# Moving the streamed kernel-block loads from the SP queue to the ACT queue, with the weight loads reordered on SP

A Trainium2 kernel in raw Bass, reviewed for correctness before it was run.

## The reference

~~~python
import numpy as np
import jax
import jax.numpy as jnp
def _softmax(x, axis=-1):
    return jax.nn.softmax(x, axis=axis)
def _gelu(x):
    return jax.nn.gelu(x, approximate=True)
def _silu(x):
    return jax.nn.silu(x)
def _sigmoid(x):
    return jax.nn.sigmoid(x)
def _layernorm(x, axis=-1, eps=1e-05):
    m = jnp.mean(x, axis=axis, keepdims=True)
    v = jnp.var(x, axis=axis, keepdims=True)
    return (x - m) / jnp.sqrt(v + eps)
def _scatter_add(tgt, idx, src, axis=0):
    return tgt.at[idx].add(src)
def _segment_sum(src, seg, n):
    return jax.ops.segment_sum(src, seg, n)
kernel_name = 'mk_dlrm_tower_d1_rec_r8_60fe41'
def setup_inputs(seed: int=0):
    np.random.seed(seed)
    _w = jnp.asarray
    def _rec_inputs():
        import jax
        import jax.numpy as jnp
        _tk = jax.random.key(seed)
        dense_ctx = jax.random.normal(jax.random.fold_in(_tk, 190), (512, 16), jnp.float32)
        ids = jnp.stack([jax.random.randint(jax.random.fold_in(_tk, 200 + f), (512,), 0, v, jnp.int32) for f, v in enumerate([12500, 12500, 12500, 125000, 1000, 12500, 1250, 1000, 1250, 1250, 12500, 1000, 1250, 125000, 125000, 1000, 1000, 12500, 12500, 1000, 12500, 1000, 1250, 1000, 1250, 1250, 1250, 1000, 1000, 1250, 1000, 1000])], axis=1)
        tbl_0 = 0.05 * jax.random.normal(jax.random.fold_in(_tk, 500 + 0), (12500, 64), jnp.float32)
        tbl_1 = 0.05 * jax.random.normal(jax.random.fold_in(_tk, 500 + 1), (12500, 64), jnp.float32)
        tbl_2 = 0.05 * jax.random.normal(jax.random.fold_in(_tk, 500 + 2), (12500, 64), jnp.float32)
        tbl_3 = 0.05 * jax.random.normal(jax.random.fold_in(_tk, 500 + 3), (125000, 64), jnp.float32)
        tbl_4 = 0.05 * jax.random.normal(jax.random.fold_in(_tk, 500 + 4), (1000, 64), jnp.float32)
        tbl_5 = 0.05 * jax.random.normal(jax.random.fold_in(_tk, 500 + 5), (12500, 64), jnp.float32)
        tbl_6 = 0.05 * jax.random.normal(jax.random.fold_in(_tk, 500 + 6), (1250, 64), jnp.float32)
        tbl_7 = 0.05 * jax.random.normal(jax.random.fold_in(_tk, 500 + 7), (1000, 64), jnp.float32)
        tbl_8 = 0.05 * jax.random.normal(jax.random.fold_in(_tk, 500 + 8), (1250, 64), jnp.float32)
        tbl_9 = 0.05 * jax.random.normal(jax.random.fold_in(_tk, 500 + 9), (1250, 64), jnp.float32)
        tbl_10 = 0.05 * jax.random.normal(jax.random.fold_in(_tk, 500 + 10), (12500, 64), jnp.float32)
        tbl_11 = 0.05 * jax.random.normal(jax.random.fold_in(_tk, 500 + 11), (1000, 64), jnp.float32)
        tbl_12 = 0.05 * jax.random.normal(jax.random.fold_in(_tk, 500 + 12), (1250, 64), jnp.float32)
        tbl_13 = 0.05 * jax.random.normal(jax.random.fold_in(_tk, 500 + 13), (125000, 64), jnp.float32)
        tbl_14 = 0.05 * jax.random.normal(jax.random.fold_in(_tk, 500 + 14), (125000, 64), jnp.float32)
        tbl_15 = 0.05 * jax.random.normal(jax.random.fold_in(_tk, 500 + 15), (1000, 64), jnp.float32)
        tbl_16 = 0.05 * jax.random.normal(jax.random.fold_in(_tk, 500 + 16), (1000, 64), jnp.float32)
        tbl_17 = 0.05 * jax.random.normal(jax.random.fold_in(_tk, 500 + 17), (12500, 64), jnp.float32)
        tbl_18 = 0.05 * jax.random.normal(jax.random.fold_in(_tk, 500 + 18), (12500, 64), jnp.float32)
        tbl_19 = 0.05 * jax.random.normal(jax.random.fold_in(_tk, 500 + 19), (1000, 64), jnp.float32)
        tbl_20 = 0.05 * jax.random.normal(jax.random.fold_in(_tk, 500 + 20), (12500, 64), jnp.float32)
        tbl_21 = 0.05 * jax.random.normal(jax.random.fold_in(_tk, 500 + 21), (1000, 64), jnp.float32)
        tbl_22 = 0.05 * jax.random.normal(jax.random.fold_in(_tk, 500 + 22), (1250, 64), jnp.float32)
        tbl_23 = 0.05 * jax.random.normal(jax.random.fold_in(_tk, 500 + 23), (1000, 64), jnp.float32)
        tbl_24 = 0.05 * jax.random.normal(jax.random.fold_in(_tk, 500 + 24), (1250, 64), jnp.float32)
        tbl_25 = 0.05 * jax.random.normal(jax.random.fold_in(_tk, 500 + 25), (1250, 64), jnp.float32)
        tbl_26 = 0.05 * jax.random.normal(jax.random.fold_in(_tk, 500 + 26), (1250, 64), jnp.float32)
        tbl_27 = 0.05 * jax.random.normal(jax.random.fold_in(_tk, 500 + 27), (1000, 64), jnp.float32)
        tbl_28 = 0.05 * jax.random.normal(jax.random.fold_in(_tk, 500 + 28), (1000, 64), jnp.float32)
        tbl_29 = 0.05 * jax.random.normal(jax.random.fold_in(_tk, 500 + 29), (1250, 64), jnp.float32)
        tbl_30 = 0.05 * jax.random.normal(jax.random.fold_in(_tk, 500 + 30), (1000, 64), jnp.float32)
        tbl_31 = 0.05 * jax.random.normal(jax.random.fold_in(_tk, 500 + 31), (1000, 64), jnp.float32)
        _rk = jax.random.fold_in(_tk, 7)
        W_top1 = 0.0606339 * jax.random.normal(jax.random.fold_in(_tk, 801), (272, 512), jnp.float32)
        W_top2 = 0.0441942 * jax.random.normal(jax.random.fold_in(_tk, 802), (512, 256), jnp.float32)
        W_top3 = 0.0625 * jax.random.normal(jax.random.fold_in(_tk, 803), (256, 1), jnp.float32)
        b_top1 = jnp.zeros((512,), jnp.float32)
        b_top2 = jnp.zeros((256,), jnp.float32)
        return (dense_ctx, ids, tbl_0, tbl_1, tbl_2, tbl_3, tbl_4, tbl_5, tbl_6, tbl_7, tbl_8, tbl_9, tbl_10, tbl_11, tbl_12, tbl_13, tbl_14, tbl_15, tbl_16, tbl_17, tbl_18, tbl_19, tbl_20, tbl_21, tbl_22, tbl_23, tbl_24, tbl_25, tbl_26, tbl_27, tbl_28, tbl_29, tbl_30, tbl_31, W_top1, b_top1, W_top2, b_top2, W_top3)
    dense_ctx, ids, tbl_0, tbl_1, tbl_2, tbl_3, tbl_4, tbl_5, tbl_6, tbl_7, tbl_8, tbl_9, tbl_10, tbl_11, tbl_12, tbl_13, tbl_14, tbl_15, tbl_16, tbl_17, tbl_18, tbl_19, tbl_20, tbl_21, tbl_22, tbl_23, tbl_24, tbl_25, tbl_26, tbl_27, tbl_28, tbl_29, tbl_30, tbl_31, W_top1, b_top1, W_top2, b_top2, W_top3 = _rec_inputs()
    def _L0_rec_setup():
        import jax, jax.numpy as jnp
        import numpy as np
        EMB_DIM = 64
        NUM_FIELDS = 32
        NUM_PAIRS = NUM_FIELDS * (NUM_FIELDS - 1) // 2
        D1 = 256
        BATCH = 256
        key = jax.random.key(seed)
        k1, k2, k3 = jax.random.split(key, 3)
        feat_emb = jax.random.normal(k1, (BATCH, NUM_FIELDS, EMB_DIM), dtype=jnp.float32)
        lim_k = float(np.sqrt(6.0 / (EMB_DIM + EMB_DIM)))
        kernel = jax.random.uniform(k2, (EMB_DIM, NUM_PAIRS, EMB_DIM), minval=-lim_k, maxval=lim_k, dtype=jnp.float32)
        lim_w = float(np.sqrt(6.0 / (NUM_PAIRS + D1)))
        W = jax.random.uniform(k3, (D1, NUM_PAIRS), minval=-lim_w, maxval=lim_w, dtype=jnp.float32)
        b = jnp.zeros((D1,), dtype=jnp.float32)
        return {'feat_emb': feat_emb, 'kernel': kernel, 'W': W, 'b': b}
    _L0_rec_all = _L0_rec_setup()
    _L0_rec_in = {k: v for k, v in _L0_rec_all.items() if k in ('kernel', 'W', 'b')}
    del _L0_rec_all
    return {'dense_ctx': dense_ctx, 'ids': ids, 'tbl_0': tbl_0, 'tbl_1': tbl_1, 'tbl_2': tbl_2, 'tbl_3': tbl_3, 'tbl_4': tbl_4, 'tbl_5': tbl_5, 'tbl_6': tbl_6, 'tbl_7': tbl_7, 'tbl_8': tbl_8, 'tbl_9': tbl_9, 'tbl_10': tbl_10, 'tbl_11': tbl_11, 'tbl_12': tbl_12, 'tbl_13': tbl_13, 'tbl_14': tbl_14, 'tbl_15': tbl_15, 'tbl_16': tbl_16, 'tbl_17': tbl_17, 'tbl_18': tbl_18, 'tbl_19': tbl_19, 'tbl_20': tbl_20, 'tbl_21': tbl_21, 'tbl_22': tbl_22, 'tbl_23': tbl_23, 'tbl_24': tbl_24, 'tbl_25': tbl_25, 'tbl_26': tbl_26, 'tbl_27': tbl_27, 'tbl_28': tbl_28, 'tbl_29': tbl_29, 'tbl_30': tbl_30, 'tbl_31': tbl_31, 'W_top1': W_top1, 'b_top1': b_top1, 'W_top2': W_top2, 'b_top2': b_top2, 'W_top3': W_top3, 'L0_rec_kernel': _L0_rec_in['kernel'], 'L0_rec_W': _L0_rec_in['W'], 'L0_rec_b': _L0_rec_in['b']}
def reference(dense_ctx, ids, tbl_0, tbl_1, tbl_2, tbl_3, tbl_4, tbl_5, tbl_6, tbl_7, tbl_8, tbl_9, tbl_10, tbl_11, tbl_12, tbl_13, tbl_14, tbl_15, tbl_16, tbl_17, tbl_18, tbl_19, tbl_20, tbl_21, tbl_22, tbl_23, tbl_24, tbl_25, tbl_26, tbl_27, tbl_28, tbl_29, tbl_30, tbl_31, W_top1, b_top1, W_top2, b_top2, W_top3, L0_rec_kernel, L0_rec_W, L0_rec_b):
    import jax
    import jax.numpy as jnp
    def _L0_rec_ref(feat_emb, kernel, W, b):
        import jax, jax.numpy as jnp
        import numpy as np
        EMB_DIM = 64
        NUM_FIELDS = 32
        NUM_PAIRS = NUM_FIELDS * (NUM_FIELDS - 1) // 2
        D1 = 256
        BATCH = 256
        num_fields = feat_emb.shape[1]
        rows, cols = np.triu_indices(num_fields, k=1)
        p = feat_emb[:, rows, :]
        q = feat_emb[:, cols, :]
        pij = jnp.einsum('bpe,dpe,bpd->bp', p, kernel, q)
        return pij @ W.T + b
    e = jnp.stack([tbl_0[ids[:, 0]], tbl_1[ids[:, 1]], tbl_2[ids[:, 2]], tbl_3[ids[:, 3]], tbl_4[ids[:, 4]], tbl_5[ids[:, 5]], tbl_6[ids[:, 6]], tbl_7[ids[:, 7]], tbl_8[ids[:, 8]], tbl_9[ids[:, 9]], tbl_10[ids[:, 10]], tbl_11[ids[:, 11]], tbl_12[ids[:, 12]], tbl_13[ids[:, 13]], tbl_14[ids[:, 14]], tbl_15[ids[:, 15]], tbl_16[ids[:, 16]], tbl_17[ids[:, 17]], tbl_18[ids[:, 18]], tbl_19[ids[:, 19]], tbl_20[ids[:, 20]], tbl_21[ids[:, 21]], tbl_22[ids[:, 22]], tbl_23[ids[:, 23]], tbl_24[ids[:, 24]], tbl_25[ids[:, 25]], tbl_26[ids[:, 26]], tbl_27[ids[:, 27]], tbl_28[ids[:, 28]], tbl_29[ids[:, 29]], tbl_30[ids[:, 30]], tbl_31[ids[:, 31]]], axis=1)
    z = _L0_rec_ref(e, L0_rec_kernel, L0_rec_W, L0_rec_b)
    z = z.reshape(z.shape[0], -1)
    h = jnp.concatenate([z, dense_ctx], axis=1)
    h = jnp.maximum(h @ W_top1 + b_top1, 0.0)
    h = jnp.maximum(h @ W_top2 + b_top2, 0.0)
    y = h @ W_top3
    return y
_drawn_inputs = setup_inputs
def setup_inputs(seed=0):
    import zlib
    import numpy as np
    out = dict(_drawn_inputs(seed))
    spreads = {'b_top1': (0.0, 0.1), 'b_top2': (0.0, 0.1), 'L0_rec_b': (0.0, 0.1)}
    factors = {'tbl_0': 3.303,
     'tbl_1': 3.068,
     'tbl_2': 3.264,
     'tbl_3': 3.445,
     'tbl_4': 3.634,
     'tbl_5': 3.196,
     'tbl_6': 3.033,
     'tbl_7': 3.08,
     'tbl_8': 3.29,
     'tbl_9': 2.954,
     'tbl_10': 3.424,
     'tbl_11': 3.242,
     'tbl_12': 3.258,
     'tbl_13': 3.309,
     'tbl_14': 3.125,
     'tbl_15': 3.443,
     'tbl_16': 3.553,
     'tbl_17': 3.222,
     'tbl_18': 3.258,
     'tbl_19': 2.949,
     'tbl_20': 3.085,
     'tbl_21': 3.588,
     'tbl_22': 3.633,
     'tbl_23': 3.117,
     'tbl_24': 3.357,
     'tbl_25': 3.181,
     'tbl_26': 3.339,
     'tbl_27': 3.3,
     'tbl_28': 3.416,
     'tbl_29': 3.548,
     'tbl_30': 3.248,
     'tbl_31': 3.337}
    for name, (base, spread) in spreads.items():
        noise = np.random.default_rng([zlib.crc32(name.encode()), seed]).standard_normal(out[name].shape)
        drawn = base * np.exp(spread * noise) if base else spread * noise
        out[name] = jnp.asarray(drawn.astype(out[name].dtype))
    for name, factor in factors.items():
        out[name] = (out[name] * factor).astype(out[name].dtype)
    return out
~~~

## The kernel before

This version deadlocked:

~~~text
DeadlockException: Deadlock detected!
simulate(): machine quiescent with 14 timeline(s) still parked — deadlock:
  core 0 I-1066: parked on SemWait { wait: SyncWait { sync_type: semaphore, id: 150, ant_name: Some("rows_doubled0"), wait_mode: sem_ge_reg, wait_value: None, wait_reg: Some("PE_tmp_1062") }, receive_overhead_ns: 12 }
  core 0 I-2253: parked on SemWait { wait: SyncWait { sync_type: semaphore, id: 152, ant_name: Some("t_ready"), wait_mode: sem_ge_reg, wait_value: None, wait_reg: Some("DVE_tmp_2249") }, receive_overhead_ns: 11 }
  core 0 I-344: parked on SemWait { wait: SyncWait { sync_type: semaphore, id: 153, ant_name: Some("product_ready"), wait_mode: sem_ge_reg, wait_value: None, wait_reg: Some("Pool_tmp_341") }, receive_overhead_ns: 35 }
  core 0 I-3583: parked on DeviceAcquire { device: Engine { engine: Activation, component: WAIT_STAGE }, role: OTHER, parts: DeviceParts { mask: 65535, mode: 0 } }
  core 0 I-3583: parked on SemWait { wait: SyncWait { sync_type: semaphore, id: 153, ant_name: Some("product_ready"), wait_mode: sem_ge_reg, wait_value: None, wait_reg: Some("Activation_tmp_3580") }, receive_overhead_ns: 8 }
  core 0 I-3584: parked on DeviceAcquire { device: Engine { engine: Activation, component: WAIT_STAGE }, role: OTHER, parts: DeviceParts { mask: 65535, mode: 0 } }
  core 0 I-3585: parked on DeviceAcquire { device: Engine { engine: Activation, component: WAIT_STAGE }, role: OTHER, parts: DeviceParts { mask: 65535, mode: 0 } }
[cut]
~~~

~~~python
from contextlib import ExitStack
import concourse.bass as bass
from concourse import mybir
FIELDS, DIM = 32, 64
PAIRS = FIELDS * (FIELDS - 1) // 2
PAIR_SPLIT = 4
PBLOCK = PAIRS // PAIR_SPLIT
BATCH, ROWS = 512, 128
TILES = BATCH // ROWS
STEPS = TILES // 2
D1, CTX, H1, H2 = 256, 16, 512, 256
SPLIT_FROM = 20
PREPS = FIELDS // 2
WHOLE_PREPS = SPLIT_FROM // 2
SLOT_PREPS = (PREPS - WHOLE_PREPS) // 2
ACT_SHARE = 0.42
POOL_UNITS = (20, 23, 26, 29, 32, 35, 38, 41)
POOL_LEVELS = (32, 16, 8)
POOL_LAG = 5
KCHUNK = 32 * DIM
RAW_BUFFERS = 3
def first_column(j):
    return (j // 2) * (j // 2 - 1) * DIM if j % 2 == 0 else (j // 2) ** 2 * DIM
def first_split_column(j):
    return (j * (j - 1) - SPLIT_FROM * (SPLIT_FROM - 1)) // 2 * DIM
KCOLS = first_column(SPLIT_FROM + 1)
KCHUNKS = -(-KCOLS // KCHUNK)
SPLIT_COLS = first_split_column(FIELDS)
def cut_units():
    units = []
    for j in range(1, FIELDS):
        parts = 1 if j <= 16 else 2 if j < FIELDS - 2 else 3
        edges = [j * c // parts for c in range(parts + 1)]
        units += [(j, a, b - a) for a, b in zip(edges, edges[1:])]
    return units
UNITS_OF = cut_units()
UNITS = len(UNITS_OF)
SEED = 2 * UNITS
T_BUFFERS = 3
PRODUCT_BUFFERS = 6
assert UNITS % T_BUFFERS == 0 and UNITS % PRODUCT_BUFFERS == 0
TAIL_STAGES = 5
TAIL_AFTER = (14, 20, 26, 32, 38)
def act_pairs(u):
    return 0 if u in POOL_UNITS else max(1, round(UNITS_OF[u][2] * ACT_SHARE))
def sums_behind(u):
    own = [u - 1] if u > 1 and u - 1 not in POOL_UNITS else []
    pooled = [u - POOL_LAG] if u - POOL_LAG in POOL_UNITS else []
    return own + pooled + ([u] if u == UNITS - 1 else [])
DVE_ORDER = [v for u in range(UNITS) for v in sums_behind(u)]
ACT_ORDER = [u for u in range(UNITS) if u not in POOL_UNITS]
assert sorted(DVE_ORDER) == list(range(1, UNITS)) and POOL_LAG < PRODUCT_BUFFERS
def summed(order, u):
    if u < 0:
        return summed(order, u + UNITS) - len(order)
    while u >= 0 and u not in order:
        u -= 1
    return order.index(u) + 1 if u >= 0 else 0
def prep_begun_by(u):
    prep = UNITS_OF[u][0] // 2
    return prep if u == 0 or UNITS_OF[u - 1][0] // 2 != prep else None
def last_unit(prep):
    return max(u for u, (j, *_) in enumerate(UNITS_OF) if j // 2 <= prep)
def slot_free(prep):
    if prep in (0, 1):
        return last_unit(WHOLE_PREPS - 2 + prep) + 1 - UNITS
    if prep in (WHOLE_PREPS, WHOLE_PREPS + 1):
        return last_unit(PREPS - 2 + prep - WHOLE_PREPS) + 1 - UNITS
    return last_unit(prep - 2) + 1
SPLIT_BEFORE = {6 + 2 * (j - SPLIT_FROM): j for j in range(SPLIT_FROM, FIELDS)}
def build(nc, tables, ids, k_cols, k_twice, w_pairs, b_pairs, ctx_t, w1, b1, w2, b2, w3, y):
    f32, f32r, i32 = mybir.dt.float32, mybir.dt.float32r, mybir.dt.int32
    ALU, ACT, AX = mybir.AluOpType, mybir.ActivationFunctionType, mybir.AxisListType
    ctx = ExitStack()
    with ctx:
        def sb(name, shape, dt=f32):
            return ctx.enter_context(nc.sbuf_tensor(name, shape, dt))
        def sem(name):
            return ctx.enter_context(nc.semaphore(name))
        k_sb = sb("k_sb", [128, KCOLS])
        ids_sb = sb("ids_sb", [ROWS, TILES + 1, FIELDS], i32)
        rows_id = [sb(f"rows_id{h}", [ROWS, FIELDS], i32) for h in range(2)]
        emb = [sb(f"emb{h}", [ROWS, FIELDS * DIM]) for h in range(2)]
        emb_parts = [[sb(f"emb_parts{s}{p}", [128, 2, ROWS], f32r) for p in range(2)] for s in range(2)]
        k_raw = [sb(f"k_raw{r}", [128, (FIELDS - 1) * DIM]) for r in range(RAW_BUFFERS)]
        k_split = sb("k_split", [128, SPLIT_COLS], f32r)
        emb_t = [[sb(f"emb_t{s}{p}", [128, ROWS]) for p in range(2)] for s in range(2)]
        product = [sb(f"product{g}", [ROWS, 16, DIM]) for g in range(PRODUCT_BUFFERS)]
        pij = [sb(f"pij{h}", [ROWS, PAIRS]) for h in range(2)]
        pij_t = sb("pij_t", [PBLOCK, PAIR_SPLIT, ROWS])
        z_t = sb("z_t", [128, D1 // 128, ROWS])
        h1_t = sb("h1_t", [128, H1 // 128, ROWS])
        h2_t = sb("h2_t", [128, H2 // 128, ROWS])
        y_row = sb("y_row", [1, ROWS + BATCH])
        ident = sb("ident", [128, 128])
        w_pairs_sb = sb("w_pairs_sb", [PBLOCK, PAIR_SPLIT, D1])
        b_pairs_sb = sb("b_pairs_sb", [128, D1 // 128])
        ctx_sb = sb("ctx_sb", [CTX, ROWS + BATCH])
        w1z_sb = sb("w1z_sb", [128, D1 // 128, H1])
        w1c_sb = sb("w1c_sb", [CTX, H1])
        b1_sb = sb("b1_sb", [128, H1 // 128])
        w2_sb = sb("w2_sb", [128, H1 // 128, H2])
        b2_sb = sb("b2_sb", [128, H2 // 128])
        w3_sb = sb("w3_sb", [128, H2 // 128])
        t_ps = [ctx.enter_context(nc.psum_tensor(f"t_ps{p}", [ROWS, 16, DIM], f32))
                for p in range(T_BUFFERS)]
        emb_ps = ctx.enter_context(nc.psum_tensor("emb_ps", [128, 512], f32))
        tail_ps = ctx.enter_context(nc.psum_tensor("tail_ps", [128, 512], f32))
        ids_loaded = sem("ids_loaded")
        ids_copied = sem("ids_copied")
        gathered = [[sem(f"gathered{h}_{m}") for m in range(FIELDS // 2)] for h in range(2)]
        k_loaded = [sem(f"k_loaded{c}") for c in range(KCHUNKS)]
        raw_loaded = [sem(f"raw_loaded{r}") for r in range(RAW_BUFFERS)]
        k_hi_ready = sem("k_hi_ready")
        k_split_ready = sem("k_split_ready")
        emb_hi_ready = sem("emb_hi_ready")
        pool_added = sem("pool_added")
        weights_loaded = sem("weights_loaded")
        zeroed = sem("zeroed")
        ident_ready = sem("ident_ready")
        emb_in_psum = sem("emb_in_psum")
        emb_copied = sem("emb_copied")
        rows_doubled = [sem(f"rows_doubled{s}") for s in range(2)]
        t_ready = sem("t_ready")
        product_ready = sem("product_ready")
        act_summed = sem("act_summed")
        dve_summed = sem("dve_summed")
        tail_mm = sem("tail_mm")
        tail_out = sem("tail_out")
        y_stored = sem("y_stored")
        gathers_begun = sem("gathers_begun")
        WEIGHTS = [(w_pairs_sb[:, :, :], w_pairs), (b_pairs_sb[:, :], b_pairs),
                   (w1z_sb[:, :, :], w1[0:D1, :].rearrange("(c p) o -> p c o", p=128)),
                   (ctx_sb[:, :], ctx_t), (w1c_sb[:, :], w1[D1:D1 + CTX, :]), (b1_sb[:, :], b1),
                   (w2_sb[:, :, :], w2.rearrange("(c p) o -> p c o", p=128)),
                   (b2_sb[:, :], b2), (w3_sb[:, :], w3)]
        block = ctx.enter_context(nc.Block())
        @block.sync
        def _(sp):
            sp.dma_start(ids_sb[:, 0:TILES, :], ids.rearrange("(t b) f -> b t f", b=ROWS)).then_inc(ids_loaded, 16)
            for c in range(KCHUNKS):
                if c >= 1:
                    sp.wait_ge(gathered[0][c - 1], 32)
                cols = slice(c * KCHUNK, min((c + 1) * KCHUNK, KCOLS))
                sp.dma_start(k_sb[:, cols], k_cols[:, cols]).then_inc(k_loaded[c], 16)
            for c, j in enumerate(range(SPLIT_FROM, FIELDS)):
                if c >= RAW_BUFFERS:
                    sp.wait_ge(k_split_ready, c - RAW_BUFFERS + 1)
                at = first_split_column(j)
                sp.dma_start(k_raw[c % RAW_BUFFERS][:, 0:j * DIM], k_twice[:, at:at + j * DIM])\
                  .then_inc(raw_loaded[c % RAW_BUFFERS], 16)
                for to, of in WEIGHTS if c == RAW_BUFFERS else []:
                    sp.dma_start(to, of).then_inc(weights_loaded, 16)
            with sp.Fori(0, STEPS) as step:
                for h in range(2):
                    for prep in range(WHOLE_PREPS, PREPS):
                        slot, before = prep % 2, (prep - WHOLE_PREPS) // 2
                        sp.wait_ge(emb_copied, SEED + (step * 2 + h) * PREPS + prep + 1)
                        for p in range(2):
                            own, other = slice(p * DIM, (p + 1) * DIM), slice((1 - p) * DIM, (2 - p) * DIM)
                            parts = emb_parts[slot][p]
                            sp.dma_start(parts[other, :, :].bitcast(f32), parts[own, :, :].bitcast(f32))\
                              .then_inc(rows_doubled[slot], 16)
            sp.wait_ge(tail_out, SEED + (TILES + 1) * TAIL_STAGES)
            sp.dma_start(y, y_row[:, ROWS:ROWS + BATCH]).then_inc(y_stored, 16)
            sp.wait_ge(y_stored, 16)
        @block.gpsimd
        def _(pool):
            pool.memset(ident[:, :], 0.0).then_inc(ident_ready, 1)
            pool.wait_ge(ident_ready, 1)
            pool.affine_select(out=ident[:, :], in_=ident[:, :], compare_op=ALU.not_equal, fill=1.0,
                               base=0, pattern=[[-1, 128]], channel_multiplier=1).then_inc(ident_ready, 1)
            pool.wait_ge(ids_loaded, 16)
            def begin_gathers(step, h):
                pool.wait_ge(product_ready, SEED + (step * 2 + h - 1) * UNITS)
                pool.tensor_copy(rows_id[h][:, :], ids_sb[:, bass.ds(step * 2 + h, 1), :]
                                 if not isinstance(step, int) else ids_sb[:, step * 2 + h, :])\
                    .then_inc(ids_copied, 1)
                pool.wait_ge(ids_copied, step * 2 + h + 1)
                pool.sem_inc(gathers_begun, 1)
            def gather(h, fields):
                for f in fields:
                    pool.indirect_dma_start(
                        emb[h][:, f * DIM:(f + 1) * DIM], None, tables[f],
                        bass.IndirectOffsetOnAxis(rows_id[h][:, f:f + 1], 0),
                    ).then_inc(gathered[h][f // 2], 16)
            def add_products(step, h, u):
                tile, n = step * 2 + h, UNITS_OF[u][2]
                pool.wait_ge(product_ready, SEED + tile * UNITS + u + 1)
                for c, left in enumerate(POOL_LEVELS):
                    begun = (tile * len(POOL_UNITS) + POOL_UNITS.index(u)) * len(POOL_LEVELS) + c
                    terms = product[u % PRODUCT_BUFFERS]
                    if c > 0:
                        pool.wait_ge(pool_added, begun)
                    pool.tensor_tensor(terms[:, 0:n, 0:left], terms[:, 0:n, 0:left],
                                       terms[:, 0:n, left:2 * left], ALU.add).then_inc(pool_added, 1)
            begin_gathers(0, 0)
            gather(0, range(FIELDS))
            share = FIELDS // len(POOL_UNITS)
            with pool.Fori(0, STEPS) as step:
                for h in range(2):
                    if h == 0:
                        begin_gathers(step, 1)
                        for c, u in enumerate(POOL_UNITS):
                            gather(1, range(c * share, (c + 1) * share))
                            add_products(step, h, u)
                    else:
                        with pool.If(step < STEPS - 1):
                            begin_gathers(step + 1, 0)
                        for c, u in enumerate(POOL_UNITS):
                            with pool.If(step < STEPS - 1):
                                gather(0, range(c * share, (c + 1) * share))
                            add_products(step, h, u)
        @block.tensor
        def _(pe):
            pe.wait_ge(ident_ready, 2)
            pe.wait_ge(zeroed, 5)
            def transpose_rows(step, h, prep):
                pe.wait_ge(emb_copied, SEED + (step * 2 + h) * PREPS + prep)
                pe.wait_ge(gathered[h][prep], (step + 1) * 32)
                rows = emb[h][:, 2 * prep * DIM:(2 * prep + 2) * DIM]
                pe.transpose(emb_ps[:, 0:ROWS], rows, ident[:, :]).then_inc(emb_in_psum, 1)
            def tail(tile, before, stage):
                pe.wait_ge(tail_out, SEED + tile * TAIL_STAGES + stage)
                if stage == 0:
                    pe.wait_ge(dve_summed, SEED + tile * len(DVE_ORDER))
                    pe.wait_ge(act_summed, SEED + tile * len(ACT_ORDER))
                    for c in range(PAIR_SPLIT):
                        done = pe.transpose(tail_ps[0:PBLOCK, c * ROWS:(c + 1) * ROWS],
                                            pij[before][:, c * PBLOCK:(c + 1) * PBLOCK], ident[:, :])
                if stage == 1:
                    pe.wait_ge(weights_loaded, 16 * len(WEIGHTS))
                    for o in range(D1 // 128):
                        for c in range(PAIR_SPLIT):
                            done = pe.matmul(tail_ps[:, o * ROWS:(o + 1) * ROWS],
                                             w_pairs_sb[:, c, o * 128:(o + 1) * 128], pij_t[:, c, :],
                                             start=c == 0, stop=c == PAIR_SPLIT - 1)
                if stage == 2:
                    for o in range(H1 // 128):
                        for c in range(D1 // 128):
                            pe.matmul(tail_ps[:, o * ROWS:(o + 1) * ROWS],
                                      w1z_sb[:, c, o * 128:(o + 1) * 128], z_t[:, c, :],
                                      start=c == 0, stop=False)
                        done = pe.matmul(tail_ps[:, o * ROWS:(o + 1) * ROWS],
                                         w1c_sb[:, o * 128:(o + 1) * 128],
                                         ctx_sb[:, bass.ds(tile * ROWS, ROWS)],
                                         start=False, stop=True)
                if stage == 3:
                    for o in range(H2 // 128):
                        for c in range(H1 // 128):
                            done = pe.matmul(tail_ps[:, o * ROWS:(o + 1) * ROWS],
                                             w2_sb[:, c, o * 128:(o + 1) * 128], h1_t[:, c, :],
                                             start=c == 0, stop=c == H1 // 128 - 1)
                if stage == 4:
                    for c in range(H2 // 128):
                        done = pe.matmul(tail_ps[0:1, 0:ROWS], w3_sb[:, c:c + 1], h2_t[:, c, :],
                                         start=c == 0, stop=c == H2 // 128 - 1)
                done.then_inc(tail_mm, 1)
            with pe.Fori(0, STEPS) as step:
                for h in range(2):
                    transpose_rows(step, h, 0)
                    for u, (j, i0, n) in enumerate(UNITS_OF):
                        prep = prep_begun_by(u)
                        if prep is not None:
                            if prep + 1 < PREPS:
                                transpose_rows(step, h, prep + 1)
                            if prep < WHOLE_PREPS:
                                pe.wait_ge(emb_copied, SEED + (step * 2 + h) * PREPS + prep + 1)
                            else:
                                doubled = (step * 2 + h) * SLOT_PREPS + (prep - WHOLE_PREPS) // 2 + 1
                                pe.wait_ge(rows_doubled[prep % 2], doubled * 32)
                        pe.wait_ge(product_ready, SEED + (step * 2 + h) * UNITS + u + 1 - T_BUFFERS)
                        banks = [(a, min(8, n - a)) for a in range(0, n, 8)]
                        if j < SPLIT_FROM:
                            at = first_column(j) + i0 * DIM
                            for c in range(at // KCHUNK, (at + n * DIM - 1) // KCHUNK + 1):
                                pe.wait_ge(k_loaded[c], 16)
                            for a, w in banks:
                                done = pe.matmul(t_ps[u % T_BUFFERS][:, a:a + w, :],
                                                 emb_t[j // 2 % 2][j % 2][:, :],
                                                 k_sb[:, at + a * DIM:at + (a + w) * DIM],
                                                 start=True, stop=True)
                        else:
                            at = first_split_column(j) + i0 * DIM
                            pe.wait_ge(k_split_ready, j - SPLIT_FROM + 1)
                            for part in range(2):
                                for a, w in banks:
                                    done = pe.matmul(t_ps[u % T_BUFFERS][:, a:a + w, :],
                                                     emb_parts[j // 2 % 2][j % 2][:, part, :],
                                                     k_split[:, at + a * DIM:at + (a + w) * DIM],
                                                     start=part == 0, stop=part == 1)
                        done.then_inc(t_ready, 1)
                        if u in TAIL_AFTER:
                            tail(step * 2 + h, 1 - h, TAIL_AFTER.index(u))
            for stage in range(TAIL_STAGES):
                tail(TILES, 1, stage)
        @block.vector
        def _(dve):
            for s in range(2):
                for p in range(2):
                    dve.memset(emb_t[s][p][(1 - p) * DIM:(2 - p) * DIM, :], 0.0).then_inc(zeroed, 1)
            dve.memset(pij[1][:, :], 0.0).then_inc(zeroed, 1)
            def sum_products(step, h, u):
                j, i0, n = UNITS_OF[u]
                tile, n = step * 2 + h, n - act_pairs(u)
                terms = product[u % PRODUCT_BUFFERS][:, 0:n, :]
                if u in POOL_UNITS:
                    done = (tile * len(POOL_UNITS) + POOL_UNITS.index(u) + 1) * len(POOL_LEVELS)
                    dve.wait_ge(pool_added, done)
                    terms = product[u % PRODUCT_BUFFERS][:, 0:n, 0:POOL_LEVELS[-1]]
                dve.wait_ge(product_ready, SEED + tile * UNITS + u + 1)
                q = j * (j - 1) // 2 + i0
                dve.tensor_reduce(pij[h][:, q:q + n], terms, AX.X, ALU.add).then_inc(dve_summed, 1)
            def split_kernel(j):
                c, at = j - SPLIT_FROM, first_split_column(j)
                dve.wait_ge(k_hi_ready, c + 1)
                low = k_split[DIM:2 * DIM, at:at + j * DIM]
                dve.tensor_tensor(low, k_raw[c % RAW_BUFFERS][DIM:2 * DIM, 0:j * DIM],
                                  low.bitcast(f32), ALU.subtract).then_inc(k_split_ready, 1)
            def split_rows(step, h, prep):
                dve.wait_ge(emb_hi_ready, (step * 2 + h) * (PREPS - WHOLE_PREPS) + prep - WHOLE_PREPS + 1)
                for p in range(2):
                    parts, own = emb_parts[prep % 2][p], slice(p * DIM, (p + 1) * DIM)
                    done = dve.tensor_tensor(parts[own, 1, :], emb_ps[own, 0:ROWS],
                                             parts[own, 0, :].bitcast(f32), ALU.subtract)
                done.then_inc(emb_copied, 1)
            with dve.Fori(0, STEPS) as step:
                for h in range(2):
                    dve.wait_ge(tail_mm, SEED + (step * 2 + h - 1) * TAIL_STAGES + 1)
                    for u, (j, i0, n) in enumerate(UNITS_OF):
                        prep = prep_begun_by(u)
                        if h == 0 and i0 == 0 and j in SPLIT_BEFORE:
                            with dve.If(step < 1):
                                split_kernel(SPLIT_BEFORE[j])
                        if prep is not None and WHOLE_PREPS <= prep + 1 < PREPS:
                            split_rows(step, h, prep + 1)
                        tile, before = step * 2 + h, u - PRODUCT_BUFFERS
                        dve.wait_ge(t_ready, SEED + tile * UNITS + u + 1)
                        dve.wait_ge(act_summed, SEED + tile * len(ACT_ORDER) + summed(ACT_ORDER, before))
                        dve.wait_ge(dve_summed, SEED + tile * len(DVE_ORDER) + summed(DVE_ORDER, before))
                        dve.tensor_tensor(
                            product[u % PRODUCT_BUFFERS][:, 0:n, :], t_ps[u % T_BUFFERS][:, 0:n, :],
                            emb[h][:, i0 * DIM:(i0 + n) * DIM].rearrange("p (i e) -> p i e", e=DIM),
                            ALU.mult).then_inc(product_ready, 1)
                        for v in sums_behind(u):
                            sum_products(step, h, v)
        @block.scalar
        def _(act):
            for s in (product_ready, act_summed, dve_summed, t_ready, emb_copied, tail_mm, tail_out):
                act.nop().then_inc(s, SEED)
            def copy_rows(step, h, prep):
                tile = step * 2 + h
                act.wait_ge(emb_in_psum, tile * PREPS + prep + 1)
                act.wait_ge(t_ready, SEED + tile * UNITS + slot_free(prep))
                for p in range(2):
                    own = slice(p * DIM, (p + 1) * DIM)
                    to = emb_t[prep % 2][p][own, :] if prep < WHOLE_PREPS else emb_parts[prep % 2][p][own, 0, :]
                    done = act.copy(to, emb_ps[own, 0:ROWS])
                done.then_inc(emb_copied if prep < WHOLE_PREPS else emb_hi_ready, 1)
            def split_kernel(j):
                c, at = j - SPLIT_FROM, first_split_column(j)
                act.wait_ge(raw_loaded[c % RAW_BUFFERS], 16 * (c // RAW_BUFFERS + 1))
                act.copy(k_split[:, at:at + j * DIM], k_raw[c % RAW_BUFFERS][:, 0:j * DIM]).then_inc(k_hi_ready, 1)
            def sum_products(step, h, u):
                j, i0, n = UNITS_OF[u]
                act.wait_ge(product_ready, SEED + (step * 2 + h) * UNITS + u + 1)
                q = j * (j - 1) // 2 + i0
                for i in range(n - act_pairs(u), n):
                    terms = product[u % PRODUCT_BUFFERS][:, i, :]
                    done = act.activation(terms, terms, ACT.Copy, accum_out=pij[h][:, q + i:q + i + 1])
                done.then_inc(act_summed, 1)
            def tail(tile, stage):
                act.wait_ge(tail_mm, SEED + tile * TAIL_STAGES + stage + 1)
                if stage == 0:
                    done = act.copy(pij_t[:, :, :].rearrange("q c b -> q (c b)"), tail_ps[0:PBLOCK, :])
                if stage == 1:
                    act.wait_ge(weights_loaded, 16 * len(WEIGHTS))
                    for o in range(D1 // 128):
                        done = act.activation(z_t[:, o, :], tail_ps[:, o * ROWS:(o + 1) * ROWS],
                                              ACT.Identity, bias=b_pairs_sb[:, o:o + 1])
                if stage == 2:
                    for o in range(H1 // 128):
                        done = act.activation(h1_t[:, o, :], tail_ps[:, o * ROWS:(o + 1) * ROWS],
                                              ACT.Relu, bias=b1_sb[:, o:o + 1])
                if stage == 3:
                    for o in range(H2 // 128):
                        done = act.activation(h2_t[:, o, :], tail_ps[:, o * ROWS:(o + 1) * ROWS],
                                              ACT.Relu, bias=b2_sb[:, o:o + 1])
                if stage == 4:
                    done = act.copy(y_row[:, bass.ds(tile * ROWS, ROWS)] if not isinstance(tile, int) else
                                    y_row[:, tile * ROWS:(tile + 1) * ROWS], tail_ps[0:1, 0:ROWS])
                done.then_inc(tail_out, 1)
            with act.Fori(0, STEPS) as step:
                for h in range(2):
                    copy_rows(step, h, 0)
                    for u, (j, i0, n) in enumerate(UNITS_OF):
                        prep = prep_begun_by(u)
                        if h == 0 and i0 == 0 and j in SPLIT_BEFORE:
                            with act.If(step < 1):
                                split_kernel(SPLIT_BEFORE[j])
                        if prep is not None and prep + 1 < PREPS:
                            copy_rows(step, h, prep + 1)
                        if u not in POOL_UNITS:
                            sum_products(step, h, u)
                        if u in TAIL_AFTER:
                            tail(step * 2 + h, TAIL_AFTER.index(u))
            for stage in range(TAIL_STAGES):
                tail(TILES, stage)
def kernel(dense_ctx, ids, W_top1, b_top1, W_top2, b_top2, W_top3, L0_rec_kernel, L0_rec_W, L0_rec_b,
           **tbl):
    import numpy as np
    import concourse.bacc as bacc
    from concourse.bass_utils import run_bass_kernel_spmd
    def columns(v):
        return np.ascontiguousarray(np.asarray(v).reshape(-1, 128).T)
    i, j = np.triu_indices(FIELDS, k=1)
    number = {(int(a), int(b)): p for p, (a, b) in enumerate(zip(i, j))}
    order = [number[a, b] for b in range(FIELDS) for a in range(b)]
    kern = np.asarray(L0_rec_kernel)[:, order, :].reshape(DIM, PAIRS * DIM)
    k_cols = np.zeros((128, KCOLS), kern.dtype)
    for f in range(1, SPLIT_FROM):
        at, q, half = first_column(f), f * (f - 1) // 2 * DIM, f % 2 * DIM
        k_cols[half:half + DIM, at:at + f * DIM] = kern[:, q:q + f * DIM]
    k_twice = np.concatenate([kern[:, SPLIT_FROM * (SPLIT_FROM - 1) // 2 * DIM:]] * 2)
    w_pairs = np.asarray(L0_rec_W)[:, order].T.reshape(PAIR_SPLIT, PBLOCK, D1).transpose(1, 0, 2)
    ctx_t = np.zeros((CTX, ROWS + BATCH), np.asarray(dense_ctx).dtype)
    ctx_t[:, ROWS:] = np.asarray(dense_ctx).T
    arrays = {f"tbl_{f}": np.asarray(tbl[f"tbl_{f}"]) for f in range(FIELDS)}
    arrays |= {
        "ids": np.asarray(ids), "k_cols": k_cols, "k_twice": k_twice, "w_pairs": np.ascontiguousarray(w_pairs),
        "b_pairs": columns(L0_rec_b), "ctx_t": ctx_t,
        "w1": np.asarray(W_top1), "b1": columns(b_top1), "w2": np.asarray(W_top2),
        "b2": columns(b_top2), "w3": columns(W_top3),
    }
    nc = bacc.Bacc("TRN2", target_bir_lowering=False, num_devices=1)
    given = {name: nc.dram_tensor(name, a.shape, mybir.dt.from_np(a.dtype), kind="ExternalInput").ap()
             for name, a in arrays.items()}
    y = nc.dram_tensor("y", (1, BATCH), mybir.dt.float32, kind="ExternalOutput").ap()
    tables = [given.pop(f"tbl_{f}") for f in range(FIELDS)]
    build(nc, tables, *given.values(), y)
    got = run_bass_kernel_spmd(nc, [arrays], core_ids=[0])
    return got.results[0]["y"].reshape(BATCH, 1)
~~~

## The change

The kernel blocks of fields 20 to 31 pass through three staging buffers before they are split into high and low parts. Their loads now come from ACT, which already waits for each block and copies it. ACT starts three loads up front, and each later split refills the buffer that the previous split emptied. SP loads the weights once most of the first gathers have landed, then goes straight to doubling the split embedding rows.

~~~diff
--- before.py
+++ after.py
@@ -142,16 +142,11 @@
                 if c >= 1:
                     sp.wait_ge(gathered[0][c - 1], 32)
                 cols = slice(c * KCHUNK, min((c + 1) * KCHUNK, KCOLS))
                 sp.dma_start(k_sb[:, cols], k_cols[:, cols]).then_inc(k_loaded[c], 16)
-            for c, j in enumerate(range(SPLIT_FROM, FIELDS)):
-                if c >= RAW_BUFFERS:
-                    sp.wait_ge(k_split_ready, c - RAW_BUFFERS + 1)
-                at = first_split_column(j)
-                sp.dma_start(k_raw[c % RAW_BUFFERS][:, 0:j * DIM], k_twice[:, at:at + j * DIM])\
-                  .then_inc(raw_loaded[c % RAW_BUFFERS], 16)
-                for to, of in WEIGHTS if c == RAW_BUFFERS else []:
-                    sp.dma_start(to, of).then_inc(weights_loaded, 16)
+            sp.wait_ge(gathered[0][FIELDS // 2 - 4], 32)
+            for to, of in WEIGHTS:
+                sp.dma_start(to, of).then_inc(weights_loaded, 16)
             with sp.Fori(0, STEPS) as step:
                 for h in range(2):
                     for prep in range(WHOLE_PREPS, PREPS):
                         slot, before = prep % 2, (prep - WHOLE_PREPS) // 2
@@ -356,20 +351,29 @@
                     own = slice(p * DIM, (p + 1) * DIM)
                     to = emb_t[prep % 2][p][own, :] if prep < WHOLE_PREPS else emb_parts[prep % 2][p][own, 0, :]
                     done = act.copy(to, emb_ps[own, 0:ROWS])
                 done.then_inc(emb_copied if prep < WHOLE_PREPS else emb_hi_ready, 1)
+            def load_raw(c):
+                at, cols = first_split_column(SPLIT_FROM + c), (SPLIT_FROM + c) * DIM
+                act.dma_start(k_raw[c % RAW_BUFFERS][:, 0:cols], k_twice[:, at:at + cols])\
+                   .then_inc(raw_loaded[c % RAW_BUFFERS], 16)
             def split_kernel(j):
                 c, at = j - SPLIT_FROM, first_split_column(j)
                 act.wait_ge(raw_loaded[c % RAW_BUFFERS], 16 * (c // RAW_BUFFERS + 1))
                 act.copy(k_split[:, at:at + j * DIM], k_raw[c % RAW_BUFFERS][:, 0:j * DIM]).then_inc(k_hi_ready, 1)
+                if c >= 1 and j + RAW_BUFFERS - 1 < FIELDS:
+                    act.wait_ge(k_split_ready, c)
+                    load_raw(c + RAW_BUFFERS - 1)
             def sum_products(step, h, u):
                 j, i0, n = UNITS_OF[u]
                 act.wait_ge(product_ready, SEED + (step * 2 + h) * UNITS + u + 1)
                 q = j * (j - 1) // 2 + i0
                 for i in range(n - act_pairs(u), n):
                     terms = product[u % PRODUCT_BUFFERS][:, i, :]
                     done = act.activation(terms, terms, ACT.Copy, accum_out=pij[h][:, q + i:q + i + 1])
                 done.then_inc(act_summed, 1)
+            for c in range(RAW_BUFFERS):
+                load_raw(c)
             def tail(tile, stage):
                 act.wait_ge(tail_mm, SEED + tile * TAIL_STAGES + stage + 1)
                 if stage == 0:
                     done = act.copy(pij_t[:, :, :].rearrange("q c b -> q (c b)"), tail_ps[0:PBLOCK, :])
~~~

## The check

The check is the build for the chip, then a run in the instruction-level simulator with its race detector on. The run must end, and the outputs must be finite and agree with the reference within bounds. The ways it can end:

A. it passes
B. a data race: two accesses to the same memory (SBUF, PSUM or DRAM) that nothing orders, a PSUM bank conflict among them
C. a semaphore race: a wait that different increments can meet, or an increment or clear that is not ordered with a wait and can change what the wait sees
D. deadlock or hang: instructions wait on each other for ever, whether the build finds the cycle, the simulator stops, or the run times out
E. NaN or inf turns up in an output or on the way
F. wrong values: finite, but they differ from the reference by more than the check allows
G. a read of memory that was never written or still holds another tile's data, or an access out of bounds
H. the build refuses the kernel: no space, an operand or instruction that the hardware rules do not allow, or a check of the builder such as low-precision accumulation
I. the chip stops the program with an error

## The review, before the run

**The old cycle.** SP's raw load `c` waited for `k_split_ready >= c - 2`. Load 11 therefore needed split 8, which DVE and ACT reach at field 22. PE cannot pass field 20 without `rows_doubled[0]`, which SP issued only after all raw loads. SP now waits only for first-round gathers, which pool issues unconditionally before its loop. That cycle is gone.

**New ACT waits.** `split_kernel` for block `c` sits before field 6+2c on both engines.
- At `act.wait_ge(k_split_ready, c)`, ACT needs DVE's split c-1, placed before field 4+2c.
- ACT has already waited for products of fields 4+2c and 5+2c, which DVE issues after that split. The wait is effectively already met.
- DVE's split `c` needs `k_hi_ready >= c + 1`, which ACT increments before its new wait.
- Field 18 is the tightest place. ACT does split 6 then `copy_rows(10)`; DVE does split 6 then `split_rows(10)`. Both use the same order.

**Counts.** Loads 0 to 2 come up front. Splits c=1..9 issue loads 3..11, and `j + RAW_BUFFERS - 1 < FIELDS` stops c=10 and c=11. All twelve load once, in tile 0 only. `raw_loaded[c % 3]` is awaited at 16·(c//3+1), with one load in flight per semaphore.

**Staging reuse.** Load c+2 overwrites slot (c-1)%3. `k_split_ready >= c` means DVE finished its subtraction of block c-1. That followed `k_hi_ready >= c`, so ACT's copy of c-1 is finished too. Width is at most 31·64 columns, which fits.

**Code past field 20, which the deadlocked run never reached.**
- `emb_copied` is incremented by ACT (preps 0–9) and DVE (10–15). Each transpose waits for all earlier preps, so increments are chained and `emb_ps` is never overwritten early.
- `emb_parts` reuse: prep 12 waits for 26 units and prep 10 for unit 41 of the previous tile. Prep 11 waits for the whole previous tile. PE waited for the doubling before those units, so the DMA is finished too.
- `rows_doubled[slot]`: two increments of 16 for each of three preps per tile, against `doubled * 32`.
- SP needs no later PE result to double prep 10. PE's transpose of prep 11 needs, besides its gathers, only DVE's `split_rows(10)`.
- Block 31 is split before field 28, before use. PE waits `j - SPLIT_FROM + 1`.
- Product slots: 48 units, six slots. Pool units are summed five units late, before reuse at six. For unit 26, unit 20 was summed at 25.
- `t_ps` reuse is held by `product_ready ... - T_BUFFERS`.
- Tail: five stages per tile plus the last tail, so `tail_out` reaches 96+25=121, SP's final wait. `weights_loaded` is 9·16=144. The dummy tail reads zeroed `pij[1]` and padded context.
- `emb` reuse: each new gather round waits for all products of the preceding tile using that buffer. SP's new `gathered[0][12]` wait is ordered before round two through `weights_loaded` and the tile 0 tail.

**Space and rules.** SBUF is roughly 201 KiB per partition, under the 208 KiB that the Trainium skill's SBUF page gives as usable. PSUM takes 6+1+1 banks. Issuing plain loads from ACT is allowed by the skill's DMA page. The earlier version already built with the same tensors and f32r operands. DVE's two SBUF inputs in `split_kernel` both start at partition 64.

**Numerics.** The two passes cover all four products of high and low parts. `emb_t`'s zero halves mask the other parity in `k_sb`, whose padding is zero. Pair order and `w_pairs` agree.

**Least trust.** The hand-over ACT → DVE → SP → PE in the split preps deserves it, because the failing run parked there and nothing later was exercised. Every link traced above has a matching wait.

Chances: A 80, B 5, C 3, D 5, E 1, F 3, G 1, H 1, I 1.

Forecast: A

## The result

The version passed the check.

## Why

**The earlier deadlock decides most of it.** In the old code order, SP's load 11 stood before the loop that doubles the rows. It waited for `sp.wait_ge(k_split_ready, c - RAW_BUFFERS + 1)`, which is 9.

The ninth split is `split_kernel(28)`, since `SPLIT_BEFORE` puts block j before field 6 + 2·(j − 20), here 22. On DVE that stands after the products of field 20, which wait on `t_ready`.

On PE, field 20 stands behind `pe.wait_ge(rows_doubled[prep % 2], doubled * 32)`. SP raises that semaphore only after load 11. So PE waits for SP, SP for DVE, and DVE for PE. The tool text agrees on two corners: `rows_doubled0` with a `PE_tmp` register and `t_ready` with a `DVE_tmp` register. SP's own line is in the cut part, so its exact wait is read from the code.

**SP now.** Before its loop SP waits for gathers of the first round. Pool issues these before its own loop, behind its own set-up, the seeds and the id load. Nothing there depends on field 20 or later.

**ACT's new wait.** `act.wait_ge(k_split_ready, c)` is met by DVE's split of block c−1, placed before field 4 + 2c. When ACT reaches field 6 + 2c it has already waited for a product at or past field 4 + 2c, which DVE issues after that split. For c = 9, ACT has summed unit 28 (field 23), while the split stands before unit 26 (field 22). The wait therefore closes no cycle.

**Staging reuse.** The load is `load_raw(c + RAW_BUFFERS - 1)`, so block c+2 goes to slot (c−1)%3. `k_split_ready >= c` shows DVE has finished reading block c−1, and DVE's `k_hi_ready` wait shows that ACT's copy of it was finished. With `load_raw(c + RAW_BUFFERS)` behind the same wait, the DMA would overwrite block c while DVE might still read it (not run).

**Counts.** Three loads up front plus c = 1..9 make twelve. The bound `j + RAW_BUFFERS - 1 < FIELDS` stops at j = 29. With `<=` there, a thirteenth load would ask for 32·64 = 2048 columns of a `k_raw` of 1984 (not run). Each load of a slot follows ACT's wait for that slot's earlier load, so `16 * (c // RAW_BUFFERS + 1)` is exact.

**The new gather wait.** `gathered[0][12]` reaches 32 in round one and grows again in round two. Round two needs all tile 0 products. These need PE past the tail stage after unit 20, which waits for all nine weight loads, which SP issues after its wait. The threshold therefore cannot be met by the wrong round.

**Code past the old stop.** For prep 12, ACT's copy waits for `t_ready` at 26 units of the tile, so PE has finished with that slot. SP's doubling follows `emb_copied`, which follows that copy.

**Not settled.** The relocated loads and the moved weight loads were run only together. The margin of the numerical comparison and the gain in time are not shown.

## On a chip

The pass leaves open how the real `float32r` product rounds against the check's bounds, and nothing shown settles that. It also leaves timing open: the Trainium skill's page "DMA: Bandwidth & Descriptors" says DMAs issued from SP and ACT run on the same 16 engines and interleave, so moving the loads adds no bandwidth. Correctness of the order rests on the semaphore waits and each engine's program order in the code, not on arrival times.

## The review in hindsight

The review was right. The deciding step was to rebuild the old cycle with numbers: "Load 11 therefore needed split 8, which DVE and ACT reach at field 22", set against PE being held at field 20. That showed the fault was SP's program order; the review then noted that SP's new wait needs first-round gathers, which depend on nothing so late.

It then tested the new wait for a fresh cycle instead of trusting the move: "The wait is effectively already met" follows from the products ACT had already awaited. The statement that ACT waited for products of both preceding fields is slightly loose where a unit belongs to Pool. At field 24, for example, unit 29 is skipped, but unit 28 still suffices, so the conclusion stands.

It also checked the reused threshold on `gathered[0][12]` against round two, which is one place where a semaphore race could have entered.

"Least trust" went to the ACT, DVE, SP, PE hand-over, sensibly, because the earlier run shows PE parked on the last link of that chain, the wait on `rows_doubled0`.

## What to carry to other kernels

When a queue issues a run of loads before it does other service work, take every wait in the run, the last included, and ask whether meeting it needs that later work. Here only the last of twelve loads closed the cycle, so checking the first few trips would not have shown it. When loads move to another engine, place every new wait in that engine's order and show that its producer was already passed. Then match the slot refilled to the slot the wait frees.
